# A change to a kernel

A Trainium2 kernel in raw Bass. Each change is traced through the code before it is run; then its result is given, and at the end why.

## The inputs

From the reference program:

~~~python
kernel_name = 'mk_xattn_ffn_d4_seqx_r8_3420c0'
~~~

The reference program's inputs, by name, type and shape:

~~~text
x: float32 [4, 256, 256]
ctx_512: float32 [4, 64, 64]
L0_xattn_Wq: float32 [256, 256]
L0_xattn_Wkv_expand: float32 [512, 64]
L0_xattn_Wout: float32 [256, 256]
L0_ffn_wg: float32 [256, 8]
L0_ffn_W: float32 [8, 256, 256]
L0_ffn_b: float32 [8, 256]
L1_xattn_Wq: float32 [2048, 256]
L1_xattn_w_kc_q: float32 [16, 128, 192]
L1_xattn_w_kc_kv: float32 [16, 128, 64]
L1_xattn_W_qr: float32 [16, 192, 64]
L1_xattn_W_kr: float32 [16, 64, 64]
L1_xattn_Wo: float32 [256, 2048]
L1_ffn_w_gate_up: float32 [2048, 256]
L1_ffn_w_proj: float32 [256, 1024]
L2_xattn_Wq: float32 [2048, 256]
L2_xattn_w_kc_q: float32 [16, 128, 192]
L2_xattn_w_kc_kv: float32 [16, 128, 64]
L2_xattn_W_qr: float32 [16, 192, 64]
L2_xattn_W_kr: float32 [16, 64, 64]
L2_xattn_Wo: float32 [256, 2048]
L2_ffn_router_w: float32 [8, 256]
L2_ffn_gate_up_proj: float32 [8, 256, 1024]
L2_ffn_down_proj: float32 [8, 512, 256]
L2_ffn_shared_gate_w: float32 [256, 512]
L2_ffn_shared_up_w: float32 [256, 512]
L2_ffn_shared_down_w: float32 [512, 256]
L3_xattn_Wq: float32 [2048, 256]
L3_xattn_w_kc_q: float32 [16, 128, 192]
L3_xattn_w_kc_kv: float32 [16, 128, 64]
L3_xattn_W_qr: float32 [16, 192, 64]
L3_xattn_W_kr: float32 [16, 64, 64]
L3_xattn_Wo: float32 [256, 2048]
L3_ffn_gate_w: float32 [64, 256]
L3_ffn_gate_bias: float32 [64]
L3_ffn_w_up_shared: float32 [256, 512]
L3_ffn_w_down_shared: float32 [512, 256]
L3_ffn_w1_experts: float32 [64, 256, 128]
L3_ffn_w2_experts: float32 [64, 128, 256]
~~~

## The kernel

This version passes the check below. Parts that the changes do not touch are left out, as marked.

~~~python
from contextlib import ExitStack
from dataclasses import dataclass
import numpy as np
import concourse.bass as bass
from concourse import mybir
ALU = mybir.AluOpType
ACT = mybir.ActivationFunctionType
F32 = mybir.dt.float32
BF16 = mybir.dt.bfloat16
AX_X = mybir.AxisListType.X
P = 128
NB, SEQ, D = 4, 256, 256
TOK = NB * SEQ
# ... lines 14 to 16 left out
HP = NH // 2
# ... lines 18 to 31 left out
class Semaphores:
# ... lines 33 to 37 left out
    def retire(self):
        old, self.used, self.ctx = Retired(self.used, self.ctx), [], ExitStack()
        return old
# ... lines 41 to 602 left out
        self.G, self.val, self.chosen, self.at, self.top, self.slot = G, val, chosen, at, top, slot
# ... lines 604 to 678 left out
def latent(nc, L, a, G, u, B, ps, S, PV, xn, XT, val, old=None, banks_free=None, add_row=None, early=None, tri16=None, ones16=None, const=None):
# ... lines 680 to 698 left out
    before = G.pair_loads
# ... lines 700 to 720 left out
    def sync(sp):
# ... lines 722 to 724 left out
        if old is not None:
            old.clear(sp)
# ... lines 727 to 731 left out
    def tensor(pe):
# ... lines 733 to 844 left out
        def attend(t):
# ... lines 846 to 849 left out
            for j in range(HP):
                mm = nc.tensor.matmul(o_ps[:, 0:D], pT[:, t % 2, j, :], PV[:, t // 2, j, :], start=j == 0, stop=j == HP - 1)
# ... lines 852 to 859 left out
        def rate(t):
            pe.wait_ge(XT_ready, t + 1)
            E_ = val.shape[2]
            for c in range(KC):
                mm = nc.tensor.matmul(x_ps[:, 0:E_], XT[:, c, t * P:(t + 1) * P], G.router[L][:, c, :], start=c == 0, stop=c == KC - 1)
# ... lines 865 to 921 left out
    def scalar(act):
# ... lines 923 to 959 left out
        for t in range(NT + 1):
# ... lines 961 to 973 left out
            if live(t - 1):
                act.wait_ge(n_turned, t)
                nc.scalar.copy(XT[:, :, (t - 1) * P:t * P], turned(x_ps)).then_inc(XT_ready, 1)
# ... lines 977 to 1006 left out
    def vector(dve):
# ... lines 1008 to 1039 left out
        def keep_folded(j):
            dve.wait_ge(pv_made, j + 1)
            nc.vector.tensor_copy(PV[:, :, j, :].rearrange("p (m r) o -> p r m o", r=2),
# ... lines 1043 to 1111 left out
def latent_layer(nc, L, a, G, S, PV, xn, XT, val, old):
    with Mem(nc, f"lat{L}") as u:
# ... lines 1114 to 1117 left out
        own = latent(nc, L, a, G, u, B, ps, S, PV, xn, XT, val, old)
# ... lines 1119 to 1124 left out
def attend_and_feed(nc, G, SC, PV, XT, qw, ready):
    FC, STEPS, HALF = 8, 16, NT // 2
    FIRST = 7
    SLOTS = NT + 4
    wg = qw[:, 0:8].rearrange("p c (k g f) -> p c k g f", k=KC, g=2)
    wd = qw[:, 8:12].rearrange("p c x -> p (c x)").rearrange("p (c o) -> p c o", o=D)
    with Mem(nc, "af1") as u:
        mx = u.sb("mx", [P, NT, NH])
        pT = u.sb("pT", [P, 2, HP, P])
        x1 = u.sb("x1", [P, 2, D])
        small = u.sb("small", [P, NT, 9])
        sg = u.sb("sg", [P, BANK])
        hid = u.sb("hid", [P, 2, BANK])
        sq = u.sb("sq", [P, 2, BANK])
        squares = u.sb("squares", [P, 2, BANK])
        ones = u.sb("ones", [P, 1])
        inv = u.sb("inv", [P, NT])
        ps = u.ps("ps", [P, 8, BANK])
        p_ps = ps[:, 0:2].rearrange("p b (j x) -> p (b j) x", x=P)
        a_ps, x_ps, g_ps = ps[:, 2], ps[:, 3], ps[:, 4:6]
        o_ps = [ps[:, 6:8].rearrange("p b (t o) -> p (b t) o", o=D), ps[:, 0:2].rearrange("p b (t o) -> p (b t) o", o=D)]
        rms_ps = x_ps[:, D:D + NT]
        names = ("shifted", "exped", "totalled", "probs", "p_turned", "pT_ready", "attended", "added", "stat", "inverted", "normed",
                 "x_turned", "XT_ready")
        (shifted, exped, totalled, probs, p_turned, pT_ready, attended, added, stat, inverted, normed, x_turned, XT_ready) = (
            u.sem(n) for n in names)
        names = ("made", "silued", "gated", "squared", "sqd", "folded", "cleared", "rms_made", "rms_scaled", "rms_raised", "fed")
        made, silued, gated, squared, sqd, folded, cleared, rms_made, rms_scaled, rms_raised, fed = (u.sem(n) for n in names)
        def live(t):
            return 0 <= t < NT
        def fresh(t):
            return ready <= t < NT
        def step_of(j):
            return j - FIRST
        def wide(v):
            return v.unsqueeze(2).to_broadcast([P, NH, HL])
        with nc.Block() as block:
            @block.tensor
            def _(pe):
                def turn_p(t):
                    need(pe, probs, t + 1 - ready)
                    need(pe, pT_ready, t)
                    for j in range(HP):
                        mm = nc.tensor.transpose(p_ps[:, j, :], SC[:, t, 2 * j:2 * j + 2, :].rearrange("p h l -> p (h l)"), G.ident[:])
                    mm.then_inc(p_turned, 1)
                def attend(t):
                    pe.wait_ge(pT_ready, t + 1)
                    need(pe, added, t)
                    for j in range(HP):
                        mm = nc.tensor.matmul(a_ps[:, 0:D], pT[:, t % 2, j, :], PV[:, t // 2, j, :], start=j == 0, stop=j == HP - 1)
                    mm.then_inc(attended, 1)
                def turn_x(t):
                    pe.wait_ge(normed, t + 1)
                    need(pe, XT_ready, t)
                    for c in range(KC):
                        mm = nc.tensor.transpose(x_ps[:, c * P:(c + 1) * P], x1[:, t % 2, c * P:(c + 1) * P], G.ident[:])
                    mm.then_inc(x_turned, 1)
                def make(s):
                    c, h = s % FC, s // FC
                    if c == 0:
                        pe.wait_ge(XT_ready, HALF * (h + 1))
                    need(pe, gated, s)
                    for g in range(2):
                        for k in range(KC):
                            mm = nc.tensor.matmul(g_ps[:, g, :], wg[:, c, k, g, :], XT[:, k, h * BANK:(h + 1) * BANK], start=k == 0, stop=k == KC - 1)
                    mm.then_inc(made, 1)
                def fold(s):
                    c, h = s % FC, s // FC
                    pe.wait_ge(gated, s + 1)
                    if s == FC:
                        pe.wait_ge(pT_ready, NT)
                    for t in range(HALF):
                        mm = nc.tensor.matmul(o_ps[h][:, t, :], hid[:, s % 2, t * P:(t + 1) * P], wd[:, c, :],
                                              start=c == 0 and t % 2 == 0, stop=c == FC - 1, skip_group_check=True)
                    mm.then_inc(folded, 1)
                def sum_squares(h):
                    pe.wait_ge(sqd, FC * (h + 1))
                    pe.wait_ge(cleared, 1)
                    pe.wait_ge(XT_ready, NT)
                    for t in range(HALF):
                        mm = nc.tensor.matmul(rms_ps[:, HALF * h + t:HALF * h + t + 1], squares[:, h, t * P:(t + 1) * P], ones[:], start=True, stop=True)
                    mm.then_inc(rms_made, 1)
                def feed(s):
                    if s < STEPS:
                        make(s)
                    if 0 < s <= STEPS:
# ... lines 1211 to 1217 stand in the diff
                        turn_x(j - 4)
                    if live(j - 2):
                        attend(j - 2)
                    if step_of(j) >= 0:
                        feed(step_of(j))
                for s in range(step_of(SLOTS), STEPS + 1):
                    feed(s)
                sum_squares(1)
            @block.scalar
            def _(act):
                def silu(s):
                    act.wait_ge(made, s + 1)
                    need(act, gated, s)
                    nc.scalar.activation(sg[:], g_ps[:, 0, :], ACT.Silu).then_inc(silued, 1)
                def square(s):
# ... lines 1233 to 1239 stand in the diff
                        need(act, attended, t - 1)
                        nc.scalar.copy(pT[:, t % 2], p_ps).then_inc(pT_ready, 1)
                    if fresh(j):
                        act.wait_ge(shifted, j + 1 - ready)
                        nc.scalar.activation(SC[:, j], SC[:, j], ACT.Exp).then_inc(exped, 1)
                    if live(j - 4):
                        t = j - 4
                        act.wait_ge(x_turned, t + 1)
                        nc.scalar.copy(XT[:, :, t * P:(t + 1) * P], x_ps[:, 0:D].rearrange("p (c x) -> p c x", c=KC)).then_inc(XT_ready, 1)
                    if step_of(j) >= 0:
                        silu(step_of(j))
                        square(step_of(j))
                for s in range(step_of(SLOTS), STEPS):
                    silu(s)
                    square(s)
            @block.gpsimd
            def _(pool):
                link = Chain(pool)
                def raise_half(h):
# ... lines 1259 to 1265 stand in the diff
                        nc.gpsimd.tensor_tensor(SC[:, t], SC[:, t], wide(mx[:, t, :]), ALU.mult).then_inc(probs, 1)
                    if live(j - 3):
                        t = j - 3
                        pool.wait_ge(stat, t + 1)
                        inverse_std(nc, link, small[:, t, :], G.power).then_inc(inverted, 1)
                raise_half(0)
                raise_half(1)
            @block.vector
            def _(dve):
                link = Chain(dve)
                def gate(s):
                    dve.wait_ge(silued, s + 1)
                    need(dve, folded, s - 1)
                    need(dve, squared, s - 1)
                    nc.vector.tensor_tensor(hid[:, s % 2, :], sg[:], g_ps[:, 1, :], ALU.mult).then_inc(gated, 1)
                def add_square(s):
                    h = s // FC
                    dve.wait_ge(squared, s + 1)
                    if s % FC == 0:
                        nc.vector.tensor_copy(squares[:, h, :], sq[:, s % 2, :]).then_inc(sqd, 1)
                    else:
                        dve.wait_ge(sqd, s)
                        nc.vector.tensor_tensor(squares[:, h, :], squares[:, h, :], sq[:, s % 2, :], ALU.add).then_inc(sqd, 1)
                def scale_half(h):
                    dve.wait_ge(rms_made, h + 1)
                    part = slice(HALF * h, HALF * (h + 1))
                    nc.vector.tensor_scalar(inv[:, part], rms_ps[:, part], 1.0 / 1024, float(np.finfo(np.float32).eps), ALU.mult, ALU.add).then_inc(rms_scaled, 1)
                def add_half(h):
                    dve.wait_ge(rms_raised, h + 1)
                    dve.wait_ge(folded, FC * (h + 1))
                    for t in range(HALF * h, HALF * (h + 1)):
                        nc.vector.scalar_tensor_tensor(out=G.X[:, t, :], in0=o_ps[h][:, t % HALF, :], scalar=inv[:, t:t + 1], in1=G.X[:, t, :],
                                                       op0=ALU.mult, op1=ALU.add).then_inc(fed, 1)
                def feed(s):
                    if s < STEPS:
                        gate(s)
                    if 0 < s <= STEPS:
                        add_square(s - 1)
                    if s == FC + 2:
                        scale_half(0)
# ... lines 1306 to 1312 stand in the diff
                        t = j - 4
                        dve.wait_ge(inverted, t + 1)
                        need(dve, x_turned, t - 1)
                        normalise(nc, G.X[:, t, :], x1[:, t % 2, :], small[:, t, :]).then_inc(normed, 1)
                    if fresh(j - 1):
                        dve.wait_ge(exped, j - ready)
                        sums(nc, dve, SC, mx, j - 1).then_inc(totalled, 1)
                    if live(j - 3):
                        t = j - 3
                        dve.wait_ge(attended, t + 1)
                        nc.vector.tensor_tensor(G.X[:, t, :], G.X[:, t, :], a_ps[:, 0:D], ALU.add).then_inc(added, 1)
                        dve.wait_ge(added, t + 1)
                        norm_stats(nc, link, G.X[:, t, :], small[:, t, :]).then_inc(stat, 1)
                    if step_of(j) >= 0:
                        feed(step_of(j))
                for s in range(step_of(SLOTS), STEPS + 1):
                    feed(s)
                scale_half(1)
                add_half(1)
                dve.wait_ge(fed, NT)
def shift(nc, dve, SC, mx, t):
    nc.vector.tensor_reduce(mx[:, t, :], SC[:, t], AX_X, ALU.max)
    dve.drain()
    return nc.vector.tensor_tensor(SC[:, t], SC[:, t], mx[:, t, :].unsqueeze(2).to_broadcast([P, NH, HL]), ALU.subtract)
def sums(nc, dve, SC, mx, t):
    nc.vector.tensor_reduce(mx[:, t, :], SC[:, t], AX_X, ALU.add)
    dve.drain()
    return nc.vector.reciprocal(mx[:, t, :], mx[:, t, :])
class FirstFold:
    def __init__(self, m, G):
        flat = G.pairs[:].rearrange("p a x -> p (a x)")
        self.wa, self.wkr = flat[:, 0:CW[-1]], flat[:, CW[-1]:CW[-1] + 2 * P]
        self.PV = m.sb("PV", [P, NB, HP, D])
        self.M = m.sb("M", [P, 2, KC, 2, 4 * 96])
        self.krT = m.sb("krT", [P, 3, NB * HL])
        self.Nw = m.sb("Nw", [P, 2, D])
        self.W2 = [m.sb("W2", [P, 3, 2, NB, 2, HL])]
        self.tab = m.sb("tab", [P, 3, 4, SEQ])
CW = [0, 1024, 1792, 2048, 3072, 3840]
def fold_piece(nc, G, F, aux, i, wa, wkr):
    wq = wa[:, CW[0]:CW[1]].rearrange("k (h i) -> k h i", h=4)
    kcq = wa[:, CW[1]:CW[2]].rearrange("k (h q) -> k h q", h=4)
    kv = wa[:, CW[2]:CW[3]].rearrange("k (h d) -> k h d", h=4)
    wo = wa[:, CW[3]:CW[4]].rearrange("k (h o) -> k h o", h=4)
    qr = wa[:, CW[4]:CW[5]].rearrange("r (c u x) -> r c u x", c=3, u=2)
    def keys(c):
        p0 = wkr[c].start_partition()
        return nc.tensor.matmul(aux[:, 0, c % 2 * 256:(c % 2 + 1) * 256], wkr[c], G.kT[p0:p0 + DC, :], start=True, stop=True)
    if i < 4:
        for ic in range(KC):
            mm = nc.tensor.matmul(aux[:, 0, ic * 192:(ic + 1) * 192], wq[:, i, ic * P:(ic + 1) * P], kcq[:, i], start=True, stop=True)
    elif i == 4:
        keys(0)
        mm = keys(1)
    elif i == 5:
        keys(2)
        for h in range(4):
            half = 64 * (h % 2)
            mm = nc.tensor.matmul(aux[half:half + 64, 1, (h // 2) * D:(h // 2 + 1) * D], kv[:, h], wo[:, h], start=True, stop=True)
    elif i < 9:
        c = i - 6
        for x in range(2):
            for e in range(2):
                mm = nc.tensor.matmul(aux[:, e, x * 256:(x + 1) * 256], qr[64 * e:64 * e + 64, c, x], F.krT[64 * e:64 * e + 64, c, :],
                                      start=True, stop=True)
    else:
        for m in range(NB // 2):
            for odd in range(2):
                for h in range(2):
                    b, to = 2 * m + odd, h ^ odd
                    mm = nc.tensor.matmul(aux[64 * to:64 * to + 64, odd, m * D:(m + 1) * D], G.kT[DC * h:DC * (h + 1), b * HL:(b + 1) * HL],
                                          F.Nw[DC * h:DC * (h + 1), i - 9], start=True, stop=True)
    return mm
def keep_folded_piece(nc, F, aux, g, i):
    if i < 4:
        return nc.scalar.copy(F.M[:, g % 2, :, :, i * 96:(i + 1) * 96], aux[:, 0, 0:384].rearrange("p (k u x) -> p k u x", k=KC, u=2))
    if i == 4:
        return nc.scalar.copy(F.krT[:, 0:2, :], aux[:, 0, :].rearrange("p (c l) -> p c l", c=2))
    if i == 5:
        nc.scalar.copy(F.krT[:, 2, :], aux[:, 0, 0:256])
# ... lines 1393 to 1405 left out
    return nc.scalar.copy(F.PV[:, :, 2 * g + i - 9, :].rearrange("p (m r) o -> p r m o", r=2), aux[:].rearrange("p r (m o) -> p r m o", m=2))
def roped_scores(nc, a, G, XT, SC, F, qw, begun, old):
    GROUPS, STEPS, PIECES, CHUNKS = 4, 6, 11, 12
    SLOTS = ((None, 0, 1), (2, 3, 4), (None, 5, 6), (7, 8, None), (None, 9, 10), (None, None, None))
    WHEN = [3 * (k // 2) + k % 2 for k in range(CHUNKS)]
    def pieces_before(n):
        return sum(p is not None for m in range(min(n, STEPS * (GROUPS - 1))) for p in SLOTS[m % STEPS])
    def chunks_begun(n):
        return sum(m <= n for m in WHEN)
    with Mem(nc, "fold1") as u:
# ... lines 1416 to 1439 left out
        names = ("w_loaded", "ones_set", "ready", "summed", "scaled", "marked", "quantised", "widened")
        w_loaded, ones_set, ready, summed, scaled, marked, quantised, widened = (u.sem(n) for n in names)
        with nc.Block() as block:
            @block.sync
            def _(sp):
                for g in range(1, GROUPS):
# ... lines 1446 to 1455 left out
                    if g == 1:
                        old.clear(sp)
# ... lines 1458 to 1460 left out
            def _(pe):
                def total(k):
# ... lines 1463 to 1467 left out
                    pe.wait_ge(ready, k + 1)
# ... lines 1469 to 1481 left out
                def project(g, st, x):
# ... lines 1483 to 1486 left out
                    for ic in range(KC):
                        mm = nc.tensor.matmul(q_ps[:, n % 2, x, :], F.M[:, g % 2, ic, x, c * P:(c + 1) * P],
                                              XT[:, ic, half * BANK:(half + 1) * BANK], start=ic == 0, stop=ic == KC - 1)
# ... lines 1490 to 1504 left out
                for g in range(GROUPS):
                    for st in range(STEPS):
                        n = g * STEPS + st
                        before, between, after = SLOTS[st] if g + 1 < GROUPS else (None, None, None)
# ... lines 1509 to 1522 left out
            def _(act):
                def start(k):
# ... lines 1525 to 1528 left out
                    link(nc.scalar.copy(wbf[:, k % 2, :], qw[:, k, :]))
                    if k:
                        act.wait_ge(summed, k)
                    nc.scalar.activation(ab[:], wbf[:, k % 2, :], ACT.Abs).then_inc(ready, 1)
                def widen(k):
                    act.wait_ge(quantised, k + 1)
                    nc.scalar.copy(qw[:, k, :], res[:]).then_inc(widened, 1)
# ... lines 1536 to 1538 left out
                def keep_scores(n):
                    g, half = n // 2, n % 2
                    act.wait_ge(scored, 3 * n + 3)
                    nc.scalar.copy(SC[:, 4 * half:4 * half + 4, 4 * g:4 * g + 4, :].rearrange("p t h l -> p t (h l)"), s_ps[:]).then_inc(sc_kept, 1)
                def exp(t):
                    act.wait_ge(shifted, t + 1)
                    nc.scalar.activation(SC[:, t], SC[:, t], ACT.Exp).then_inc(exped, 1)
                link = Chain(act)
                act.dma_start(qw[:, 0, :], a["L1_gu"][0, 0].rearrange("p k g f -> p (k g f)")).then_inc(first_loaded, 16)
                act.dma_start(qw[:, 1:8].rearrange("p c x -> p (c x)").rearrange("p (c x) -> p c x", c=7),
                              a["L1_gu"].rearrange("e c p k g f -> (e c) p (k g f)")[1:8].rearrange("c p x -> p c x")).then_inc(w_loaded, 16)
                act.dma_start(qw[:, 8:12].rearrange("p c x -> p (c x)").rearrange("p (e c x) -> p e c x", e=2, c=4),
# ... lines 1551 to 1553 left out
                for g in range(GROUPS):
                    for st in range(STEPS):
                        n = g * STEPS + st
                        before, between, after = SLOTS[st] if g + 1 < GROUPS else (None, None, None)
# ... lines 1558 to 1580 left out
            def _(dve):
# ... lines 1582 to 1585 left out
                for n in range(GROUPS * STEPS):
# ... lines 1587 to 1615 left out
                    if n == GROUPS * STEPS - 3:
                        dve.wait_ge(sc_kept, 2 * GROUPS - 1)
                        shift(nc, dve, SC, mx, 0).then_inc(shifted, 1)
                    if n == GROUPS * STEPS - 2:
                        dve.wait_ge(exped, 1)
                        sums(nc, dve, SC, mx, 0).then_inc(totalled, 1)
                for t in range(1, begun):
                    shift(nc, dve, SC, mx, t).then_inc(shifted, 1)
                for t in range(1, begun):
                    dve.wait_ge(exped, t + 1)
                    sums(nc, dve, SC, mx, t).then_inc(totalled, 1)
            @block.gpsimd
            def _(pool):
# ... lines 1629 to 1637 left out
                for t in range(begun):
                    pool.wait_ge(totalled, t + 1)
                    nc.gpsimd.tensor_tensor(SC[:, t], SC[:, t], mx[:, t, :].unsqueeze(2).to_broadcast([P, NH, HL]), ALU.mult).then_inc(probs, 1)
# ... lines 1641 to 1643 left out
def routed_layer(nc, L, a, G, E, K, NTL, XT, xn, val, wa, wb, w_loaded, sw1, sw2, s_loaded, out=None, old=None, up1=None, val_next=None, early=None):
# ... lines 1645 to 1648 left out
    F = 4 * P if GLU else P
# ... lines 1650 to 1661 left out
    with Mem(nc, f"moe{L}") as u:
# ... lines 1663 to 1710 left out
        if GLU:
# ... lines 1712 to 1714 left out
            wb_second = XT[:].rearrange("p c (w x o) -> p (c w) x o", w=1, o=D)
        else:
            wa_second = XT[:, 0, :].rearrange("p (w c f) -> p w c f", c=KC, f=F)
            wb_second = XT[:, 1, :].rearrange("p (w c o) -> p w c o", c=FC, o=D)
# ... lines 1719 to 1778 left out
        if GLU:
# ... lines 1780 to 1789 left out
            then = latent(nc, L + 1, a, G, u, B, ps, w[:, 0:8192].rearrange("p (c b h l) -> p c b h l", c=KC, b=NB, h=NH),
                          wb[:].rearrange("p e c o -> p (e c o)").rearrange("p (b j o) -> p b j o", b=NB, j=HP),
                          xn, XT, val_next, banks_free=banks_free, add_row=add_row,
                          early=early, tri16=tri16, ones16=ones16, const=const)
        with nc.Block() as block:
            @block.sync
            def _(sp):
# ... lines 1797 to 1800 left out
                if GLU:
                    old.clear(sp)
# ... lines 1803 to 1866 left out
            def _(pe):
                def s_make(q):
# ... lines 1869 to 1871 left out
                    if GLU:
                        need(pe, s_up, q)
                        for g in range(2):
                            for k in range(KC):
                                mm = nc.tensor.matmul(s_ps[:, g, :], sw1[c // 2][:, c % 2, k, g, :], XT[:, k, h * BANK:(h + 1) * BANK],
                                                      start=k == 0, stop=k == KC - 1)
                    else:
                        need(pe, s_half, q - 1)
                        for k in range(KC):
                            mm = nc.tensor.matmul(s_ps[:, q % 2, :], sw1[:, c, k, :], XT[:, k, h * BANK:(h + 1) * BANK],
# ... lines 1882 to 2254 left out
def sorted_layer(nc, a, G, early, XT, xn, val, sw1, sw2, out):
    E, K, NTL, FIXED = 64, TOP, 80, 32
    SUB, H, F = P // 2, 2, P
# ... lines 2258 to 2261 left out
    with Mem(nc, "f3") as u:
# ... lines 2263 to 2289 left out
        wa_second = XT[:, 0, :].rearrange("p (w c f) -> p w c f", c=KC, f=F)
        wb_second = XT[:, 1, :].rearrange("p (w c o) -> p w c o", c=1, o=D)
# ... lines 2292 to 2301 left out
        stored, before = G.loaded, list(G.x_loads)
# ... lines 2303 to 2320 left out
        with nc.Block() as block:
# ... lines 2322 to 2365 left out
            def _(pe):
                def s_make(q):
# ... lines 2368 to 2371 left out
                    for k in range(KC):
                        mm = nc.tensor.matmul(s_ps[:, q % 2, :], sw1[:, c, k, :], XT[:, k, h * BANK:(h + 1) * BANK], start=k == 0, stop=k == KC - 1)
# ... lines 2374 to 2552 left out
                def keep_y(n):
                    need(dve, stored[n % YR], 16 * (before[n % YR] + n // YR))
                    dve.wait_ge(folded, n + 1)
                    nc.vector.tensor_copy(y[:, n % YR, :], y_ps[:, n % 2, 0:D]).then_inc(y_kept, 1)
                second_b = {}
                def keep_wb(n):
                    if n == FIXED:
                        weights_landed(dve)
                        dve.wait_ge(rows_ready, 1)
                        dve.wait_ge(s_made, SQ)
                    if n % 4 == 0:
                        load_rows(expert_row, mybir.EngineType.DVE, 1, n, second_b, E - 1)
                    need(dve, folded, n - WR + 1)
                    nc.vector.tensor_copy(wb_second[:, n % WR].rearrange("p c o -> p (c o)"),
                                          wb[:, bass.ds(second_b[n], 1)].rearrange("p e c o -> p (e c o)")).then_inc(wb_kept, 1)
                for i in range(PAIRS + 2):
                    for n in pair(i - 1):
                        need(dve, h_turned, n - 1)
                        dve.wait_ge(made, n + 1)
                        nc.vector.tensor_scalar(r[:, n % 2, :], h_ps[:, n % 2, 0:F], 0.0, None, ALU.max).then_inc(acted, 1)
                    for n in pair(i - 1):
                        if n >= FIXED:
                            keep_wb(n)
                    for n in pair(i - 2):
                        keep_y(n)
                    if i % 2 == 0 and i // 2 < 4 + 3 * K:
                        weigh(i // 2)
                for k in range(PAIRS // 2 + 1, 4 + 3 * K):
                    weigh(k)
                for t in range(NT):
                    dve.wait_ge(got[t], got_before[t] + 16)
                    for k in range(K):
                        c = t * K + k
                        if c:
                            dve.wait_ge(added, c)
                        nc.vector.scalar_tensor_tensor(out=G.X[:, t, :], in0=planes[:, t, k, :], scalar=weight[:, c:c + 1], in1=G.X[:, t, :],
                                                       op0=ALU.mult, op1=ALU.add).then_inc(added, 1)
                dve.wait_ge(added, NT * K)
def program(nc, a, out):
    sems = Mem.sems = Semaphores(nc)
    G = Mem(nc, "g")
    with G:
        G.ident = G.sb("ident", [P, P])
        G.power = G.sb("power", [P, 2])
        G.X = G.sb("X", [P, NT, D])
        G.ctxT = G.sb("ctxT", [DC, NB * HL])
        G.kT = G.sb("kT", [P, NB * HL])
        G.tri = G.sb("tri", [P, P])
        G.iota = G.sb("iota", [P, 1])
        G.count = G.sb("count", [P, P], BF16)
        G.count32 = G.sb("count32", [P, P])
        G.router = {L: G.sb(f"router{L}", [P, KC, E]) for L, E in ((0, 8), (2, 8), (3, 64))}
        G.bias = G.sb("bias", [P, 64])
        G.loaded = [G.ctx.enter_context(nc.semaphore(f"x_loaded{s}")) for s in range(8)]
        G.got = [G.ctx.enter_context(nc.semaphore(f"row_got{s}")) for s in range(8)]
        G.x_loads, G.row_loads = [0] * 8, [0] * 8
        G.pairs = G.sb("pairs", [P, 2, 2048])
        G.pair_loaded = [G.ctx.enter_context(nc.semaphore(f"pair_loaded{s}")) for s in range(2)]
        G.pair_loads = 0
        def load_pairs(L):
            for p in range(2):
                nc.sync.dma_start(G.pairs[:, p, 0:1536], a[f"L{L}_wa"][p]).then_inc(G.pair_loaded[p], 16)
                nc.sync.dma_start(G.pairs[DC * p:DC * (p + 1), p, 1536:2048], a[f"L{L}_wb"][p]).then_inc(G.pair_loaded[p], 16)
        G.sorted = nc.dram_tensor("sorted", (SORTED, WIDE), F32, kind="Internal").ap()
        G.filled = [G.ctx.enter_context(nc.semaphore(f"filled{s}")) for s in range(2)]
        G.sent = [G.ctx.enter_context(nc.semaphore(f"sent{s}")) for s in range(2)]
        G.s_loaded = {L: G.ctx.enter_context(nc.semaphore(f"s_loaded{L}")) for L in (2, 3)}
        def load_routed(L, m, wa_shape, wb_shape):
            wa = m.sb("wa", wa_shape)
            wb = m.sb("wb", wb_shape)
            w_loaded = m.sem("w_loaded")
            nc.scalar.dma_start(wa[:].rearrange("p e c f -> p (e c f)"), a[f"L{L}_wa2"]).then_inc(w_loaded, 16)
            nc.scalar.dma_start(wb[:].rearrange("p e c o -> p (e c o)"), a[f"L{L}_wb2"]).then_inc(w_loaded, 16)
            return wa, wb, w_loaded
        with Mem(nc, "L1q") as w:
            XT = w.sb("XT", [P, KC, TOK])
            G.zero = w.sb("zero", [P, WIDE])
            F = FirstFold(w, G)
            layer0(nc, a, G, XT, F)
            old = sems.retire()
# ... lines 2633 to 2642 stand in the diff
            sw2 = w.sb("sw2", [P, 4, D])
            XT = w.sb("XT", [P, KC, TOK])
            xn = w.sb("xn", [P, NT, D])
            val = w.sb("val", [P, NT, 64])
            early = Early(G, val, w.sb("chosen", [P, NT, 64], BF16), w.sb("at", [P, NT, 64]), w.sb("top", [P, NT, 8]),
                          w.sb("slot", [P, NT, 8], mybir.dt.int32))
            with Mem(nc, "L2w") as v:
                val2 = v.sb("val", [P, NT, 8])
                sw1 = (up1[:].rearrange("p f c x -> p (f c x)").rearrange("p (f c g x) -> p f c g x", f=2, c=KC, g=2),
                       v.sb("sw1", [P, 2, KC, 2, P])[:])
                for h in range(2):
                    nc.scalar.dma_start(sw1[h], a["L2_sw1"][:, 2 * h:2 * h + 2]).then_inc(G.s_loaded[2], 16)
                nc.scalar.dma_start(sw2[:], a["L2_sw2"]).then_inc(G.s_loaded[2], 16)
                with Mem(nc, "L2a") as m:
                    S = m.sb("S", [P, KC, NB, NH, HL])
                    PV = m.sb("PV", [P, NB, HP, D])
                    latent_layer(nc, 2, a, G, S, PV, xn, XT, val2, old)
                old.release()
                old = sems.retire()
                load_pairs(3)
                with Mem(nc, "f2") as m:
                    wa, wb, w_loaded = load_routed(2, m, [P, 8, KC, 1024], [P, 8, 4, D])
                    routed_layer(nc, 2, a, G, 8, 1, 12, XT, xn, val2, wa, wb, w_loaded, sw1, sw2, G.s_loaded[2], old=old, up1=up1, val_next=val, early=early)
                old.release()
            sorted_layer(nc, a, G, early, XT, xn, val, up1, sw2, out)
def rope_tables(length, dim):
    inv = (1.0 / 10000.0 ** (np.arange(0, dim, 2, dtype=np.float32) / np.float32(dim))).astype(np.float32)
    f = np.arange(length, dtype=np.float32)[:, None] * inv[None, :]
    return np.repeat(np.sin(f), 2, axis=-1).astype(np.float32), np.repeat(np.cos(f), 2, axis=-1).astype(np.float32)
def lay_out(inp):
    a = {"x": inp["x"].reshape(TOK, D), "ctx_512": inp["ctx_512"].reshape(NB * HL, DC)}
    a["c_ident"] = np.eye(P, dtype=np.float32)
    sin, cos = rope_tables(HL, DC)
    sign = np.concatenate([-np.ones(DC // 2), np.ones(DC // 2)]).astype(np.float32)
    a["c_rope_k"] = np.stack([np.concatenate([cos, cos]), np.concatenate([sin * sign, sin * sign])])
    a["c_head_mask"] = (np.arange(P)[:, None] // 16 == np.arange(8)[None]).astype(np.float32)
    a["c_causal"] = np.where(np.arange(HL)[None] <= np.arange(P)[:, None], 0.0, -1e30).astype(np.float32)
    a["L0_wkvT"] = inp["L0_xattn_Wkv_expand"].T
    a["L0_wqT"] = inp["L0_xattn_Wq"].T
    a["L0_woutT"] = inp["L0_xattn_Wout"].T
    a["L0_ffn_wg"] = inp["L0_ffn_wg"]
    a["L0_w"] = inp["L0_ffn_W"].reshape(8, D, KC, P).transpose(3, 2, 0, 1).reshape(P, -1)
    a["L0_b"] = np.concatenate([inp["L0_ffn_b"], np.zeros((P - 8, D), np.float32)])
    a["c_tri"] = np.triu(np.ones((P, P), np.float32), 1)
    a["c_count"] = np.tile(np.arange(P, dtype=np.float32)[None], (P, 1))
    a["c_iota"] = np.arange(P, dtype=np.float32)[:, None]
    def pair(x, rows):
        r, h, c = x.shape
        return x.reshape(r, HP, 2, c).transpose(1, 0, 2, 3).reshape(HP, rows, 2 * c)
    for L in (1, 2, 3):
        w = {k: inp[f"L{L}_xattn_{k}"] for k in ("Wq", "w_kc_q", "w_kc_kv", "W_qr", "W_kr", "Wo")}
        wq = pair(w["Wq"].reshape(NH, P, D).transpose(1, 0, 2), P)
        kcq = w["w_kc_q"].transpose(2, 0, 1)
        qr = w["W_qr"].transpose(1, 0, 2)
        kv = pair(w["w_kc_kv"].transpose(1, 0, 2), P)
        wo = pair(w["Wo"].reshape(D, NH, P).transpose(2, 1, 0), P)
        kr = pair(w["W_kr"].transpose(1, 0, 2), DC)
        if L == 1:
            def four(x):
                return x.reshape(4, 4, *x.shape[1:])
            wq1 = four(w["Wq"].reshape(NH, P, D)).transpose(0, 2, 1, 3).reshape(4, P, -1)
            kcq1 = four(w["w_kc_q"]).transpose(0, 2, 1, 3).reshape(4, P, -1)
            kv1 = four(w["w_kc_kv"]).transpose(0, 2, 1, 3).reshape(4, P, -1)
            wo1 = four(w["Wo"].reshape(D, NH, P).transpose(1, 2, 0)).transpose(0, 2, 1, 3).reshape(4, P, -1)
            qr1 = np.zeros((4, 2, DC, 3, 2, P), np.float32)
            for g in range(4):
                for c in range(3):
                    for e in range(2):
                        h = c + e
                        lo, hi = max(96 * h, P * c), min(96 * h + 96, P * c + P)
                        for half in range(2):
                            qr1[g, e, :, c, half, lo - P * c:hi - P * c] = w["W_qr"][4 * g + h, 96 * half + lo - 96 * h:96 * half + hi - 96 * h].T
            a["L1_wa"] = np.concatenate([wq1, kcq1, kv1, wo1, qr1.reshape(4, P, -1)], axis=2)
            kr1 = four(w["W_kr"])
            a["L1_wb"] = np.concatenate([kr1[:, h] for h in (0, 1, 1, 2, 2, 3)], axis=2)
            continue
        a[f"L{L}_wa"] = np.concatenate([wq, pair(kcq[:P], P), pair(qr[:P], P), kv, wo], axis=2)
        a[f"L{L}_wb"] = np.concatenate([pair(kcq[P:], DC), pair(qr[P:], DC), kr], axis=2)
    sin, cos = (x.T for x in rope_tables(SEQ, 192))
    packed = np.arange(4 * 96).reshape(3, P) % 96
# ... lines 2723 to 2756 left out
~~~

## The check

Each version is built for the chip and then run in the instruction-level simulator with its race detector on. The run must end, and the outputs must be finite and agree with the reference within bounds. A version can fail by a data race, a semaphore race, a deadlock, NaN or inf, wrong values, a read of memory that it has not written, or a refusal by the build. The simulator fills memory that was never written with NaN and refuses most reads of bytes that still belong to an earlier tile. The race detector takes semaphore waits and drains, with what follows from them, as order. Queue order serves between TensorE's matmuls and transposes, except in the row-tile case below; on another engine it does not order a compute instruction's write after an earlier compute instruction's read, whatever the distance. It also counts as data races, when nothing orders them, two engines on one PSUM bank and 32-partition quadrant, reads included; two matmuls from different row tiles of one tiling mode into one bank and quadrant; and two Pool instructions in which different Q7 cores both read or both write the same 16 partitions, the cores being counted from each operand's start partition. A wait on an engine's compute instruction covers its earlier compute instructions. Most reads of SBUF or PSUM bytes last written under another tensor's name are refused, padding included.

## Change 1, to the kernel above

~~~diff
--- before.py
+++ after.py
@@ -1211,7 +1211,7 @@
                         fold(s - 1)
                     if s == FC + 1:
                         sum_squares(0)
-                for j in range(2, SLOTS):
+                for j in range(ready, SLOTS):
                     if live(j - 2):
                         turn_p(j - 2)
                     if live(j - 4):
@@ -1233,7 +1233,7 @@
                     act.wait_ge(gated, s + 1)
                     need(act, sqd, s - 1)
                     nc.scalar.activation(sq[:, s % 2, :], hid[:, s % 2, :], ACT.Square).then_inc(squared, 1)
-                for j in range(2, SLOTS):
+                for j in range(ready, SLOTS):
                     if live(j - 2):
                         t = j - 2
                         act.wait_ge(p_turned, t + 1)
@@ -1259,7 +1259,7 @@
                     pool.wait_ge(rms_scaled, h + 1)
                     part = inv[:, HALF * h:HALF * (h + 1)]
                     nc.gpsimd.tensor_tensor(part, part, G.power[:, 0:1].to_broadcast([P, HALF]), ALU.pow).then_inc(rms_raised, 1)
-                for j in range(2, SLOTS):
+                for j in range(ready, SLOTS):
                     if fresh(j - 1):
                         t = j - 1
                         pool.wait_ge(totalled, t + 1 - ready)
@@ -1306,7 +1306,7 @@
                     if s == FC + 3:
                         add_half(0)
                 nc.vector.memset(ones[:], 1.0).then_inc(cleared, 1)
-                for j in range(2, SLOTS):
+                for j in range(ready, SLOTS):
                     if fresh(j):
                         shift(nc, dve, SC, mx, j).then_inc(shifted, 1)
                     if live(j - 4):
@@ -2633,10 +2633,10 @@
             qw = w.sb("qw", [P, 12, BANK])
             with Mem(nc, "L1a") as m:
                 SC = m.sb("SC", [P, NT, NH, HL])
-                roped_scores(nc, a, G, XT, SC, F, qw, 2, old)
+                roped_scores(nc, a, G, XT, SC, F, qw, 1, old)
                 old.release()
                 load_pairs(2)
-                attend_and_feed(nc, G, SC, F.PV, XT, qw, 2)
+                attend_and_feed(nc, G, SC, F.PV, XT, qw, 1)
         old = sems.retire()
         with Mem(nc, "L23w") as w:
             up1 = w.sb("sw1", [P, 4, KC, P])
~~~

### Trace

1. The hunks in order.
   - PE loop: first `j` goes from 2 to `ready`.
   - ACT loop: the same.
   - Pool loop: the same.
   - DVE loop: the same.
   - `program`: `begun` of `roped_scores` and `ready` of `attend_and_feed` go from 2 to 1. These touch rows of `SC`, `mx`, and `shifted`, `exped`, `totalled`, `probs` in both blocks. No printed tile, bank or shape changes.

2. PE, with NT = 8 and SLOTS = 12. At j=1, `live(-1)` and `live(-3)` are false and `step_of(1)` = -6, so nothing is issued. At j=2, `turn_p(0)` asks `need(pe, probs, 0)`; `need(pe, pT_ready, 0)` for t=0 already takes a zero. At j=3, `turn_p(1)` asks for probs 1, at j=6 `turn_p(4)` for 4, and at j=9 `turn_p(7)` for 7. Seven increments must come from Pool.

3. ACT. At j=1, `fresh(1)` holds: it waits shifted 1 and runs Exp on row 1. At j=2 it waits p_turned 1, copies `pT[:,0]`, waits shifted 2 and runs Exp on row 2. At j=7 it waits shifted 7 and runs Exp on row 7. Seven Exps serve rows 1 to 7.

4. Pool. At j=1, `fresh(0)` is false. At j=2 it takes row 1: totalled 1, multiply, probs 1. At j=8 it takes row 7: totalled 7, probs 7. That agrees with step 2. `live(j - 3)` starts at j=3 as before, so `inverted` is untouched.

5. DVE. `memset(ones)`, then j=1 does `shift` on row 1, shifted 1. At j=2 it shifts row 2, then `dve.wait_ge(exped, j - ready)` = 1 and `sums` on row 1, totalled 1. At j=5 it waits exped 4 and sums row 4. At j=8 it waits exped 7 and sums row 7. Every row is shifted, exponentiated and totalled once.

6. Could the new trip close a cycle? Pool's probs 1 needs totalled 1, which needs exped 1, which needs shifted 1; none needs PE. DVE's wait for exped 2 at j=3 sits behind ACT's p_turned 1, met by the unwaited `turn_p(0)`. From j=3 on, the work per trip is that of the old code with counts one higher. No cycle.

7. Hazards on row 1. `shift` reads `mx[:,1]` and `sums` overwrites it; the wait on exped 1 follows ACT's wait on shifted 1, so the read is complete. Both helpers drain between reduce and use, which orders the same-engine read after write. Pool reads `mx[:,1]` after totalled, PE reads SC row 1 after probs 1. `mx` row 0 of af1 is never read. Closed.

8. In `roped_scores`, row 0 is shifted at n=21 and summed at n=22; both of DVE's `range(1, begun)` loops become empty. Pool runs t=0 with totalled 1. Row 1 holds raw scores in half 0, whose last piece is increment 7 of `sc_kept`; DVE waited for 7 at n=21, so the moved read in af1 is ordered after its writer. No row is normalised twice or missed.

9. Does ACT still call exactly one `exp`? Those calls are in lines left out. A generic `begun` there gives exped 1; a fixed `exp(1)` would wait shifted 2, but no printed line shows one.

10. What did the removed row-1 waits also cover? With two rows, DVE's wait on exped 2 would follow the last `keep_scores(7)`, if that second Exp came later on ACT. Now the printed code waits only for `sc_kept` 7. Could that copy still read `s_ps` while `turn_p(0)` writes banks 0 and 1? The bank of `s_ps`, the end of the ACT stream and what the block end orders are not printed. For SC rows 4 to 7, `shift` on row 4 at j=4 comes after exped 2 of af1, and that wait covers ACT's earlier copy. The PSUM side stays an open risk, with no printed fault.

11. The counts agree on all four engines and no operand is new. The riskiest access is DVE's read of SC row 1 at j=1, closed by `dve.wait_ge(sc_kept, 2 * GROUPS - 1)`. The remaining doubt is the unprinted tail of ACT in `roped_scores`, where a race would come before anything else. The forecast is a pass.

Verdict before the run: it passes the check (chance of passing: 70 in 100).

### Result

The version passed the check. It also gave the right result on a Trainium2 chip.

## Why change 1 passed

A near version deadlocked:

~~~text
DeadlockException: Deadlock detected!
simulate(): machine quiescent with 12 timeline(s) still parked — deadlock:
  Core 0: ACT waits for DVE, DVE waits for ACT.
  Core 0: ACT is stuck at I-3596 (Activation, kernel.py:1244): af1_shifted (Sem209) is 1 and must be >= 2. DVE I-3800 (TensorTensor, kernel.py:1336) would add 1, but comes 5 instructions after I-3795, where DVE is stuck; 4 more instructions would add to it.
  Core 0: DVE is stuck at I-3795 (TensorReduce, kernel.py:1338): af1_exped (Sem210) is 0 and must be >= 1. ACT I-3596 (Activation, kernel.py:1244) would add 1, but ACT is stuck at it; 5 more instructions would add to it.
[cut]
~~~

From that version to this one:

~~~diff
--- before.py
+++ after.py
@@ -1212,5 +1212,5 @@
                     if s == FC + 1:
                         sum_squares(0)
-                for j in range(2, SLOTS):
+                for j in range(ready, SLOTS):
                     if live(j - 2):
                         turn_p(j - 2)
@@ -1234,5 +1234,5 @@
                     need(act, sqd, s - 1)
                     nc.scalar.activation(sq[:, s % 2, :], hid[:, s % 2, :], ACT.Square).then_inc(squared, 1)
-                for j in range(2, SLOTS):
+                for j in range(ready, SLOTS):
                     if live(j - 2):
                         t = j - 2
@@ -1260,5 +1260,5 @@
                     part = inv[:, HALF * h:HALF * (h + 1)]
                     nc.gpsimd.tensor_tensor(part, part, G.power[:, 0:1].to_broadcast([P, HALF]), ALU.pow).then_inc(rms_raised, 1)
-                for j in range(2, SLOTS):
+                for j in range(ready, SLOTS):
                     if fresh(j - 1):
                         t = j - 1
@@ -1307,5 +1307,5 @@
                         add_half(0)
                 nc.vector.memset(ones[:], 1.0).then_inc(cleared, 1)
-                for j in range(2, SLOTS):
+                for j in range(ready, SLOTS):
                     if fresh(j):
                         shift(nc, dve, SC, mx, j).then_inc(shifted, 1)
~~~

The rule comes from the code: `fresh(t)` is `ready <= t < NT`, so with `ready` 1 the new block owns row 1, and only trip `j` = 1 shifts and exponentiates it. The waits count from `ready`. `act.wait_ge(shifted, j + 1 - ready)` asks for 2 at `j` = 2, one each for rows 1 and 2.

Starting at `ready` gives DVE the row 1 `shift` and ACT its Exp at `j` = 1. At `j` = 2, DVE's row 2 `shift` makes `shifted` 2, and `dve.wait_ge(exped, j - ready)` is already served by row 1's Exp.

The near version kept `range(2, SLOTS)`, so row 1 got neither. At `j` = 2 DVE's row 2 `shift` was its first, leaving `af1_shifted` at 1 while ACT at I-3596 needed 2. DVE stood at I-3795, the reduce of `sums` for row 1, needing `af1_exped` 1, which only I-3596 could give. The next `shift`, I-3800, lay beyond that wait. The message shows exactly these values.

In the kernel before the change `ready` was 2, equal to the literal start, so no row was skipped. The PE and Pool loops do nothing at `j` = 1 (`live` and `fresh(0)` are false); the ACT and DVE starts decide it.

The trace in hindsight. The forecast was right. Steps 3 and 5 decided it: Exp and `shift` on row 1 at `j` = 1, then counts of 7 for rows 1 to 7. Step 6 traced the waits without a cycle. Step 8's count also holds: half 0 of the last group is increment 7 of `sc_kept`.

Step 11 named the read of row 1 after `sc_kept` as the riskiest access, whereas the near run shows the first trip was the tighter point. Steps 9 and 10 rested on left-out lines: the number of `exp` calls and the bank of `s_ps`. The pass settles both for the simulator: neither a stall nor a race was reported. Step 2 took the meaning of `need` with zero from its use, since its definition is left out.

To carry over. When a split point between two blocks moves, check that each engine's loop starts early enough to take the first row the later block owns, because waits counted from that row also expect the increments of a skipped trip.
